# A change to a kernel

A Trainium2 kernel in raw Bass. Each change is traced through the code before it is run; then its result is given, and at the end why.

## The inputs

From the reference program:

~~~python
kernel_name = 'mk_adj_resnorm_d1_adj_256_0024ed'
_drawn_inputs = setup_inputs
def setup_inputs(seed: int = 0):
    np.random.seed(seed)
    _w = jnp.asarray
    def _rec_inputs():
        import jax
        import jax.numpy as jnp
        _gk = jax.random.key(seed)
        x = -0.0002144 + 1 * jax.random.normal(jax.random.fold_in(_gk, 1), (16, 1024, 256), jnp.float32)
        _a = jax.random.bernoulli(jax.random.fold_in(_gk, 2), 0.03125, (16, 1024, 1024))
        _a = jnp.logical_or(_a, jnp.swapaxes(_a, -1, -2))
        _a = jnp.logical_or(_a, jnp.eye(1024, dtype=bool))
        adj = _a.astype(jnp.int32)
        return x, adj
    x, adj = _rec_inputs()
    def _L0_gnn_setup():
        import jax, jax.numpy as jnp
        import numpy as np
        B, N, D, T = (512, 50, 256, 64)
        NEG = -9000000000000000.0
        LRELU_SLOPE = 0.2
        key = jax.random.key(seed)
        k0, k1, k2, k3, k4 = jax.random.split(key, 5)
        hidden = jax.random.normal(k0, (B, N, D), dtype=jnp.float32)
        adj = jax.random.randint(k1, (B, N, N), 0, 6, dtype=jnp.int32)
        A_interval = jax.random.uniform(k2, (B, N, N), dtype=jnp.float32)
        stdv = 1.0 / np.sqrt(D)
        a_rel = jax.random.uniform(k3, (5, D), dtype=jnp.float32, minval=-stdv, maxval=stdv)
        t_rel = jax.random.uniform(k4, (5, T), dtype=jnp.float32, minval=-stdv, maxval=stdv)
        time_w = jnp.asarray(1.0 / 10.0 ** np.linspace(0, 9, T, dtype=np.float32))
        return {'hidden': hidden, 'adj': adj, 'A_interval': A_interval, 'a_rel': a_rel, 't_rel': t_rel, 'time_w': time_w}
    _L0_gnn_all = _L0_gnn_setup()
    _L0_gnn_in = {k: v for k, v in _L0_gnn_all.items() if k in ('a_rel', 't_rel', 'time_w', )}
    del _L0_gnn_all
    return {
        "x": x,
        "adj": adj,
        "L0_gnn_a_rel": _L0_gnn_in["a_rel"],
        "L0_gnn_t_rel": _L0_gnn_in["t_rel"],
        "L0_gnn_time_w": _L0_gnn_in["time_w"],
    }
def setup_inputs(seed=0):
    import zlib
    import numpy as np
    out = dict(_drawn_inputs(seed))
    spreads = {}
    factors = {'L0_gnn_t_rel': 4.969, 'L0_gnn_time_w': 8.0}
    for name, (base, spread) in spreads.items():
        noise = np.random.default_rng([zlib.crc32(name.encode()), seed]).standard_normal(out[name].shape)
        drawn = base * np.exp(spread * noise) if base else spread * noise
        out[name] = jnp.asarray(drawn.astype(out[name].dtype))
    for name, factor in factors.items():
        out[name] = (out[name] * factor).astype(out[name].dtype)
    return out
~~~

## The kernel

This version passes the check below. Parts that the changes do not touch are left out, as marked.

~~~python
import math
from contextlib import ExitStack
import concourse.bass as bass
from concourse import mybir
ALU = mybir.AluOpType
ACT = mybir.ActivationFunctionType
AX_X = mybir.AxisListType.X
F32 = mybir.dt.float32
F32R = mybir.dt.float32r
BF16 = mybir.dt.bfloat16
I32 = mybir.dt.int32
P = 128
BANK = 512
NEG = -9.0e15
SLOPE = 0.2
EPS = 1e-5
MASKED = 2.0 ** 80
SUSPECT = 2.0 ** 78
ROUND = 1.5 * 2.0 ** 23
TWO_PI_HI = 6.28125
TWO_PI_MID = float.fromhex("0x1.fb4p-10")
TWO_PI_LO = 2.0 * math.pi - TWO_PI_HI - TWO_PI_MID
RSQRT_MAGIC = float(0x5F3759DF)
NEWTON_STEPS = 3
NEWTON_OPS = 3 + 3 * NEWTON_STEPS
SETS = [
    [[(1, 0, 2), (0, 0, 1)], [(2, 0, 3)]],
    [[(3, 0, 4)]],
    [[(4, 0, 3)]],
    [[(4, 3, 2)], [(5, 0, 3)]],
    [[(5, 3, 3)], [(6, 0, 4)]],
    [[(6, 4, 3)]],
    [[(7, 0, 4)]],
    [[(7, 4, 4)]],
]
GROUPS = sum(len(s) for s in SETS)
GROUPS_BEFORE = [sum(len(s) for s in SETS[:k]) for k in range(len(SETS))]
GROUPS_TO_ROW = [max(n + 1 for n, g in enumerate(sum(SETS, [])) if any(r == row for r, _, _ in g)) for row in range(8)]
ADJ_SLOTS = 4
PREP = 12
SCORES = 9
PAIR = 16
def triangle(row):
    return (2, 0)[row] if row < 2 else row * (row + 1) // 2
def relation_attention(nc: bass.Bass, x: bass.AP, adj: bass.AP, a_rel: bass.AP, t_rel: bass.AP, time_w: bass.AP,
                       out: bass.AP):
    B, N, D = x.shape
    R, T = t_rel.shape
    TILES = N // P
    ALL = B * TILES
    DC = D // P
    HALVES = N // BANK
    PER = BANK // P
    BLOCKS = triangle(TILES)
    assert TILES == len(SETS) and PAIR == 2 * TILES and ALL % PAIR == 0
    with ExitStack() as ctx:
        def sb(name, shape, dt=F32):
            return ctx.enter_context(nc.sbuf_tensor(name, shape, dt))
        def psum(name, shape):
            return ctx.enter_context(nc.psum_tensor(name, shape, F32))
        def sem(name):
            return ctx.enter_context(nc.semaphore(name))
# ... lines 63 to 71 left out
        x_rows = sb("x_rows", [P, PAIR, D])
# ... lines 73 to 84 left out
        pT_hi = sb("pT_hi", [P, 2, TILES, P], F32R)
        pT_lo = sb("pT_lo", [P, 2, TILES, P], F32R)
        y = sb("y", [P, 2, TILES, D])
        lows = sb("lows", [P, PAIR, 2])
        low = sb("low", [P, PAIR])
        sums = sb("sums", [P, PAIR])
        inv = sb("inv", [P, PAIR])
        stats = sb("stats", [P, PAIR, 6])
        moments = sb("moments", [P, 2, TILES, 2])
        rstd = sb("rstd", [P, 2, TILES])
        shift = sb("shift", [P, 2, TILES])
        newton = sb("newton", [P, TILES])
        extremes = sb("extremes", [P, 2, TILES])
# ... lines 98 to 101 left out
        ps_pT = psum("ps_pT", [P, TILES, P])
        ps_o = psum("ps_o", [P, D])
# ... lines 104 to 126 left out
        out_stored = [sem(f"out_stored_{k}") for k in range(2)]
# ... lines 128 to 141 left out
        low_ready = sem("low_ready")
        probs_ready = sem("probs_ready")
        pT_ready = sem("pT_ready")
        pT_hi_ready = sem("pT_hi_ready")
        pT_lo_ready = sem("pT_lo_ready")
        o_ready = sem("o_ready")
        inv_ready = sem("inv_ready")
        y_ready = sem("y_ready")
        stats_ready = sem("stats_ready")
        moments_ready = sem("moments_ready")
        extremes_step = sem("extremes_step")
        norm_step = sem("norm_step")
        norm_ready = sem("norm_ready")
# ... lines 155 to 181 left out
        g_rstd_step = sem("g_rstd_step")
# ... lines 183 to 186 left out
        def until(engine, semaphore, count, loop, per_pair):
            if loop is not None:
                engine.wait_ge(semaphore, loop * per_pair + count)
            elif count > 0:
                engine.wait_ge(semaphore, count)
        def until_all(engine, loop, *needs):
            if loop is None:
                for semaphore, count, per_pair in needs:
                    until(engine, semaphore, count, loop, per_pair)
                return
            values = [engine.to_reg(loop * per_pair + count) for _, count, per_pair in needs]
            engine.wait_ge(ident_ready, 1)
            for (semaphore, _, _), value in zip(needs, values):
                engine.wait_ge(semaphore, value)
        def steps(engine, step, first, last):
            for q in range(first, PAIR):
                step(q, None)
            with engine.Fori(1, ALL // PAIR - 1) as pair:
                for q in range(PAIR):
                    step(q, pair)
            for q in range(ALL - PAIR, last):
                step(q, None)
        def present(index, loop):
            return loop is not None or 0 <= index < ALL
        block = ctx.enter_context(nc.Block())
        @block.sync
        def _(sp):
            def at(index, loop, size):
                return bass.ds(loop * PAIR + index, size) if loop is not None else slice(index, index + size)
            def load_params():
                with nc.allow_non_contiguous_dma(reason="a few hundred words of parameters, once"):
                    for k in range(DC):
                        sp.dma_start(a_cols[:, k, :], a_rel[:, k * P:(k + 1) * P].rearrange("r d -> d r")).then_inc(params_loaded, 16)
                    sp.dma_start(t_cols[:], t_rel.rearrange("r t -> t r")).then_inc(params_loaded, 16)
                    sp.dma_start(w_col[:], time_w.rearrange("(t a) -> t a", a=1)).then_inc(params_loaded, 16)
            def step(q, loop):
                g = q + PREP + 2
                if g % 2 == 0 and present(g, loop):
                    until(sp, y_ready, g + 2 - PAIR, loop, PAIR)
                    sp.dma_start(x_rows[:, g % PAIR:g % PAIR + 2, :], x_blocks[:, at(g, loop, 2), :]).then_inc(x_loaded[g % PAIR // 2], 16)
                j = q + 5
                if present(j, loop):
                    until(sp, mask_ready, j - ADJ_SLOTS + 1, loop, PAIR)
                    sp.dma_start(adj_rows[:, j % ADJ_SLOTS, :], adj_tiles[:, at(j, loop, 1), :].rearrange("p a j -> p (a j)")).then_inc(adj_loaded[j % ADJ_SLOTS], 16)
                if q % TILES == 6 and present(q - TILES, loop):
                    done = q - 6 - TILES
                    until(sp, applied, done + TILES, loop, PAIR)
                    sp.dma_start(out_blocks[:, at(done, loop, TILES), :], y[:, done // TILES % 2, :, :]).then_inc(out_stored[done // TILES % 2], 16)
            def general():
                with sp.Fori(0, B) as b:
                    sp.dma_start(g_x, x_blocks[:, bass.ds(b * TILES, TILES), :]).then_inc(g_x_loaded, 16)
                    with sp.Fori(0, TILES) as t:
                        sp.dma_start(g_adj, adj_tiles[:, bass.ds(b * TILES + t, 1), :].rearrange("p a j -> p (a j)")).then_inc(g_adj_loaded, 16)
                        sp.wait_ge(g_normed, b * TILES + t + 1)
                        sp.dma_start(out_blocks[:, bass.ds(b * TILES + t, 1), :].rearrange("p a d -> p (a d)"), g_out).then_inc(g_stored, 16)
                sp.wait_ge(g_stored, 16 * ALL)
            for q in range(-PREP - 2, -PREP):
                step(q, None)
            load_params()
            steps(sp, step, -PREP, ALL + TILES - 1)
            for stored in out_stored:
                sp.wait_ge(stored, 8 * B)
            sp.wait_ge(flag_ready, 1)
            with sp.If(sp.value_load(flag[0:1, 0:1]) != 0):
                general()
        @block.gpsimd
        def _(pool):
            pool.memset(ident[:], 0.0).then_inc(ident_zero, 1)
            pool.wait_ge(ident_zero, 1)
            pool.affine_select(out=ident[:], in_=ident[:], compare_op=ALU.not_equal, fill=1.0, base=0,
                               pattern=[[-1, P]], channel_multiplier=1).then_inc(ident_ready, 1)
            def make_mask(j, loop):
                until_all(pool, loop, (adj_loaded[j % ADJ_SLOTS], 16 * (j // ADJ_SLOTS + 1), 16 * PAIR // ADJ_SLOTS), (low_ready, j - 1, PAIR))
                pool.tensor_scalar(mask[:, j % 2, :], adj_rows[:, j % ADJ_SLOTS, :], -1.0, -MASKED, ALU.add, ALU.mult).then_inc(mask_ready, 1)
            def split_x(g, loop):
                half, c = g // TILES % 2, g % TILES
                until_all(pool, loop, (x_loaded[g % PAIR // 2], 16 * (g // PAIR + 1), 16),
                          (o_ready, (g // TILES - 1) * TILES, PAIR))
                pool.tensor_scalar(x_hi[:, half, c, :], x_rows[:, g % PAIR, :], 1.0, 1.0, ALU.mult, ALU.mult).then_inc(x_hi_ready, 1)
                until(pool, x_hi_ready, g + 1, loop, PAIR)
                pool.tensor_tensor(x_lo[:, half, c, :], x_rows[:, g % PAIR, :], x_hi[:, half, c, :].bitcast(F32),
                                   ALU.subtract).then_inc(x_lo_ready, 1)
            def split_ax(g, loop):
                until(pool, ax_hi_ready, g + 1, loop, PAIR)
                pool.tensor_tensor(ax_lo[:, g % TILES, :, :], ax[:, g % 2, :, :], ax_hi[:, g % TILES, :, :].bitcast(F32),
                                   ALU.subtract).then_inc(ax_lo_ready, 1)
            def apply_norm(g, loop):
                half, c = g // TILES % 2, g % TILES
                until_all(pool, loop, (norm_ready, g // TILES + 1, 2))
                pool.tensor_scalar(y[:, half, c, :], y[:, half, c, :], rstd[:, half, c:c + 1], shift[:, half, c:c + 1],
                                   ALU.mult, ALU.add).then_inc(applied, 1)
            def step(q, loop):
                if present(q + 2, loop):
                    make_mask(q + 2, loop)
                if present(q + PREP, loop):
                    split_ax(q + PREP, loop)
                if present(q + TILES, loop):
                    split_x(q + TILES, loop)
                if 1 <= q % TILES <= 4:
                    for g in range(2):
                        g += q - q % TILES - TILES + 2 * (q % TILES - 1)
                        if present(g, loop):
                            apply_norm(g, loop)
            steps(pool, step, -PREP, ALL + TILES - 1)
        @block.scalar
        def _(act):
            act.wait_ge(angles_ready, 1)
            act.activation(phase[:, 1, :], phase[:, 0, :], ACT.Sin).then_inc(cosines_ready, 1)
            def copy_pT(q, loop):
                for h in range(HALVES):
                    until(act, pT_ready, 2 * q + h + 1, loop, 2 * PAIR)
                    if h == 0:
                        until(act, o_ready, q - 1, loop, PAIR)
                    act.activation(pT_hi[:, q % 2, h * PER:(h + 1) * PER, :], ps_pT[:, h * PER:(h + 1) * PER, :],
                                   ACT.Copy).then_inc(pT_hi_ready, 1)
            def slopes(s, loop):
                for k, group in enumerate(SETS[s % TILES]):
# ... lines 304 to 307 left out
                    act.activation(slope[:, n % 2, 0:width], ps_scores[:, n % 2, 0:width], ACT.Identity,
                                   bias=neg_c[:, 1:2], scale=SLOPE).then_inc(slope_ready, 1)
            def copy_xT(g, loop):
                until(act, xT_ready, g + 1, loop, PAIR)
                until(act, group_multiplied, (g // TILES - 1) * GROUPS, loop, 2 * GROUPS)
                c = g % TILES * P
                act.activation(xT_hi[:, g // TILES % 2, :, c:c + P], ps_x[:], ACT.Copy).then_inc(xT_hi_ready, 1)
            def exponentials(q, loop):
                until(act, low_ready, q + 1, loop, PAIR)
                act.activation(probs[:, q % 2, :], probs[:, q % 2, :], ACT.Exp, bias=low[:, q % PAIR:q % PAIR + 1],
                               scale=-1.0, accum_out=sums[:, q % PAIR:q % PAIR + 1]).then_inc(probs_ready, 1)
            def copy_ax(g, loop):
                until(act, ax_ready, g + 1, loop, PAIR)
                until(act, group_multiplied, (g // TILES - 1) * GROUPS + GROUPS_TO_ROW[g % TILES], loop, 2 * GROUPS)
                act.activation(ax_hi[:, g % TILES, :, :], ax[:, g % 2, :, :], ACT.Copy).then_inc(ax_hi_ready, 1)
            def step(q, loop):
                if present(q, loop):
                    copy_pT(q, loop)
                if present(q + PREP, loop):
                    copy_xT(q + PREP, loop)
                if present(q + 1, loop):
                    exponentials(q + 1, loop)
                if present(q + PREP, loop):
                    copy_ax(q + PREP, loop)
                if q == -SCORES:
                    act.wait_ge(c_ready, 3)
                if present(q + SCORES, loop):
                    slopes(q + SCORES, loop)
            def general():
                with act.Fori(0, B) as b:
                    for k in range(DC):
                        for h in range(HALVES):
                            act.wait_ge(g_xT_ready, b * (DC * HALVES) + (k * HALVES + h + 1))
                            act.activation(g_xT[:, k, h * BANK:(h + 1) * BANK],
                                           ps_pT[:, h * PER:(h + 1) * PER, :].rearrange("p c i -> p (c i)"),
                                           ACT.Copy).then_inc(g_xT_copied, 1)
                    with act.Fori(0, TILES) as t:
                        g = b * TILES + t
                        for r in range(R):
                            act.wait_ge(g_scores_ready, g * R + (r + 1))
                            if r > 0:
                                act.wait_ge(g_leaky_ready, g * R + r)
                            act.activation(g_biased, ps_sT[:], ACT.Identity, bias=c_all[:, r:r + 1]).then_inc(g_biased_ready, 1)
                        act.wait_ge(g_low_ready, g + 1)
                        act.activation(g_alpha, g_alpha, ACT.Exp, bias=low[:, 0:1], accum_out=sums[:, 0:1]).then_inc(g_probs_ready, 1)
                        act.wait_ge(g_pT_ready, g + 1)
                        act.activation(g_pT, ps_pT[:], ACT.Copy).then_inc(g_pT_copied, 1)
            steps(act, step, -PREP, ALL)
            act.wait_ge(flag_ready, 1)
            with act.If(act.value_load(flag[0:1, 0:1]) != 0):
                general()
        @block.vector
        def _(dve):
            def newton_rsqrt(after, result, value, tmp):
                after(dve.tensor_scalar(value, value, EPS, None, ALU.add))
                after(dve.tensor_scalar(result.bitcast(I32), value.bitcast(I32), 1, None, ALU.logical_shift_right))
                after(dve.tensor_scalar(result.bitcast(I32), result.bitcast(I32), -1.0, RSQRT_MAGIC, ALU.mult, ALU.add))
                for _ in range(NEWTON_STEPS):
                    after(dve.tensor_tensor(tmp, result, result, ALU.mult))
                    after(dve.scalar_tensor_tensor(out=tmp, in0=tmp, scalar=-0.5, in1=value, op0=ALU.mult, op1=ALU.mult))
                    after(dve.scalar_tensor_tensor(out=result, in0=tmp, scalar=1.5, in1=result, op0=ALU.add, op1=ALU.mult))
            def parameters():
                dve.memset(ones[:], 1.0).then_inc(setup_step, 1)
                dve.memset(extremes[:], 0.0).then_inc(setup_step, 1)
                for r in range(R):
                    dve.memset(phase[:, 2, r:r + 1], float(r + 1)).then_inc(setup_step, 1)
                count = R + 2
                dve.wait_ge(setup_step, count)
                dve.wait_ge(params_loaded, 16 * (DC + 2))
                def after(instruction):
                    nonlocal count
                    count += 1
                    instruction.then_inc(setup_step, 1)
                    dve.wait_ge(setup_step, count)
                for k in range(DC):
                    after(dve.tensor_scalar(neg_a[:, k, :], ones[:], a_cols[:, k, 0:1], -1.0, ALU.mult, ALU.mult))
                angle, turns = phase[:, 0, :], phase[:, 1, :]
                after(dve.tensor_scalar(angle, phase[:, 2, :], w_col[:, 0:1], None, ALU.mult))
                after(dve.tensor_scalar(turns, angle, 1.0 / (2.0 * math.pi), ROUND, ALU.mult, ALU.add))
                after(dve.tensor_scalar(turns, turns, -ROUND, None, ALU.add))
                for part in (TWO_PI_HI, TWO_PI_MID, TWO_PI_LO):
                    after(dve.scalar_tensor_tensor(out=angle, in0=turns, scalar=-part, in1=angle, op0=ALU.mult, op1=ALU.add))
                after(dve.scalar_tensor_tensor(out=angle, in0=angle, scalar=-1.0, in1=angle, op0=ALU.mult, op1=ALU.max))
                dve.tensor_scalar(angle, angle, -1.0, math.pi / 2, ALU.mult, ALU.add).then_inc(angles_ready, 1)
            def time_terms():
                dve.wait_ge(cosines_ready, 1)
                dve.tensor_tensor(phase[:, 3, :], phase[:, 1, :], t_cols[:], ALU.mult).then_inc(time_terms_ready, 1)
                dve.wait_ge(c_summed, 1)
                dve.tensor_copy(c_all[:], ps_o[:, 0:R]).then_inc(c_ready, 1)
                dve.wait_ge(c_ready, 1)
                dve.tensor_scalar(neg_c[:, 0:1], c_all[:, 0:1], -1.0, None, ALU.mult).then_inc(c_ready, 1)
                dve.tensor_scalar(neg_c[:, 1:2], c_all[:, 0:1], -SLOPE, None, ALU.mult).then_inc(c_ready, 1)
                dve.wait_ge(c_ready, 3)
            def lower_pT(q, loop):
                for h in range(HALVES):
                    c = slice(h * PER, (h + 1) * PER)
                    until(dve, pT_hi_ready, 2 * q + h + 1, loop, 2 * PAIR)
                    dve.tensor_tensor(pT_lo[:, q % 2, c, :], ps_pT[:, c, :], pT_hi[:, q % 2, c, :].bitcast(F32),
                                      ALU.subtract).then_inc(pT_lo_ready, 1)
            def mask_scores(q, loop):
                t, slot = q % TILES, q % PAIR
                split = (t + 1) * P
                until_all(dve, loop, (mask_ready, q + 1, PAIR), (group_stored, (q // TILES + 1) * GROUPS, 2 * GROUPS),
                          (pT_ready, 2 * q - 2, 2 * PAIR))
                own = scores[:, q // TILES % 2, triangle(t):triangle(t) + t + 1, :].rearrange("p c i -> p (c i)")
                first = dve.tensor_tensor_reduce(out=probs[:, q % 2, 0:split], in0=own, in1=mask[:, q % 2, 0:split],
                                                 scale=1.0, scalar=3.0e38, op0=ALU.add, op1=ALU.min,
                                                 accum_out=lows[:, slot, 0:1] if t < TILES - 1 else low[:, slot:slot + 1])
                if t == TILES - 1:
                    first.then_inc(low_ready, 1)
                    return
                until_all(dve, loop, (sT_ready, q // TILES * (TILES - 1) + t + 1, 2 * (TILES - 1)))
                dve.tensor_tensor_reduce(out=probs[:, q % 2, split:N], in0=ps_sT[:, split:N], in1=mask[:, q % 2, split:N],
                                         scale=1.0, scalar=3.0e38, op0=ALU.add, op1=ALU.min,
                                         accum_out=lows[:, slot, 1:2]).then_inc(masked_part, 1)
                until(dve, masked_part, q // TILES * (TILES - 1) + t + 1, loop, 2 * (TILES - 1))
                dve.tensor_tensor(low[:, slot:slot + 1], lows[:, slot, 0:1], lows[:, slot, 1:2], ALU.min).then_inc(low_ready, 1)
            def store_scores(s, loop):
                for k, group in enumerate(SETS[s % TILES]):
                    n = s // TILES * GROUPS + GROUPS_BEFORE[s % TILES] + k
                    row, column, _ = group[0]
                    count = sum(count for _, _, count in group)
                    place = triangle(row) + column
                    until(dve, slope_ready, n + 1, loop, 2 * GROUPS)
                    dve.scalar_tensor_tensor(out=scores[:, s // TILES % 2, place:place + count, :].rearrange("p c i -> p (c i)"),
                                             in0=ps_scores[:, n % 2, 0:count * P], scalar=neg_c[:, 0:1],
                                             in1=slope[:, n % 2, 0:count * P], op0=ALU.add, op1=ALU.min).then_inc(group_stored, 1)
            def scale_x(g, loop):
                c = g % TILES * P
                until(dve, xT_hi_ready, g + 1, loop, PAIR)
                until(dve, ax_lo_ready, g - 1, loop, PAIR)
                dve.tensor_tensor(ax[:, g % 2, :, :], ps_x[:], neg_a[:], ALU.mult).then_inc(ax_ready, 1)
                dve.tensor_tensor(xT_lo[:, g // TILES % 2, :, c:c + P], ps_x[:],
                                  xT_hi[:, g // TILES % 2, :, c:c + P].bitcast(F32), ALU.subtract).then_inc(xT_lo_ready, 1)
            def residual(q, loop):
                half, t, slot = q // TILES % 2, q % TILES, q % PAIR
                until(dve, probs_ready, q + 1, loop, PAIR)
                dve.reciprocal(inv[:, slot:slot + 1], sums[:, slot:slot + 1]).then_inc(inv_ready, 1)
                until(dve, inv_ready, q + 1, loop, PAIR)
                until(dve, o_ready, q + 1, loop, PAIR)
                if t == 0:
                    until(dve, out_stored[half], 16 * (q // PAIR), loop, 16)
                dve.scalar_tensor_tensor(out=y[:, half, t, :], in0=ps_o[:], scalar=inv[:, slot:slot + 1],
                                         in1=x_rows[:, slot, :], op0=ALU.mult, op1=ALU.add).then_inc(y_ready, 1)
            def row_moments(q, loop):
                half, t, slot = q // TILES % 2, q % TILES, q % PAIR
                until(dve, y_ready, q + 1, loop, PAIR)
                dve.bn_stats(stats[:, slot, :], y[:, half, t, :]).then_inc(stats_ready, 1)
                until_all(dve, loop, (stats_ready, q + 1, PAIR))
                dve.bn_aggr(moments[:, half, t, :], stats[:, slot, :]).then_inc(moments_ready, 1)
            def normalisers(n, loop):
                half = n % 2
                until(dve, moments_ready, (n + 1) * TILES, loop, PAIR)
                done = n * (NEWTON_OPS + 1)
                def after(instruction):
                    nonlocal done
                    done += 1
                    instruction.then_inc(norm_step, 1)
                    until(dve, norm_step, done, loop, 2 * (NEWTON_OPS + 1))
                newton_rsqrt(after, rstd[:, half, :], moments[:, half, :, 1], newton[:])
                after(dve.scalar_tensor_tensor(out=shift[:, half, :], in0=moments[:, half, :, 0], scalar=-1.0,
                                               in1=rstd[:, half, :], op0=ALU.mult, op1=ALU.mult))
                for k, op in enumerate((ALU.min, ALU.max)):
                    until(dve, extremes_step, 2 * n + k, loop, 4)
                    dve.tensor_tensor(extremes[:, k, :], extremes[:, k, :], low[:, half * TILES:(half + 1) * TILES],
                                      op).then_inc(extremes_step, 1)
                dve.engine_nop().then_inc(norm_ready, 1)
            def step(q, loop):
                if q == -SCORES - 1:
                    time_terms()
                if present(q + 1, loop):
                    mask_scores(q + 1, loop)
                if present(q, loop):
                    lower_pT(q, loop)
                if present(q + PREP, loop):
                    scale_x(q + PREP, loop)
                if present(q - 1, loop):
                    residual(q - 1, loop)
                    row_moments(q - 1, loop)
                if present(q + SCORES, loop):
                    store_scores(q + SCORES, loop)
                if q % TILES == 0 and present(q - TILES, loop):
                    normalisers(q // TILES - 1, loop)
            def raise_flag():
                dve.wait_ge(extremes_step, 2 * B)
                dve.tensor_reduce(suspect[:, 0:1], extremes[:, 0, :], AX_X, ALU.min).then_inc(suspect_step, 1)
                dve.tensor_reduce(suspect[:, 1:2], extremes[:, 1, :], AX_X, ALU.max).then_inc(suspect_step, 1)
                dve.wait_ge(suspect_step, 2)
                dve.tensor_scalar(suspect[:, 0:1], suspect[:, 0:1], -1.0, None, ALU.mult).then_inc(suspect_step, 1)
                dve.wait_ge(suspect_step, 3)
                dve.tensor_tensor(suspect[:, 2:3], suspect[:, 0:1], suspect[:, 1:2], ALU.max).then_inc(suspect_step, 1)
                dve.wait_ge(suspect_step, 4)
                dve.tensor_scalar(suspect[:, 3:4], suspect[:, 2:3], SUSPECT, None, ALU.is_ge).then_inc(suspect_ready, 1)
                dve.wait_ge(suspects_summed, 1)
                dve.tensor_copy(flag[:], ps_x[0:1, 0, 0:1]).then_inc(flag_ready, 1)
            def general():
                with dve.Fori(0, B) as b:
                    with dve.Fori(0, TILES) as t:
                        g = b * TILES + t
                        dve.wait_ge(g_xT_copied, b * (DC * HALVES) + DC * HALVES)
                        for r in range(R):
                            for k in range(DC):
                                last = dve.tensor_scalar(g_ax[:, r, k, :], g_xT[:, k, bass.ds(t * P, P)], a_cols[:, k, r:r + 1],
                                                         None, ALU.mult)
                        last.then_inc(g_ax_ready, 1)
                        dve.memset(g_alpha, NEG).then_inc(g_cleared, 1)
                        dve.wait_ge(g_cleared, g + 1)
                        dve.wait_ge(g_adj_loaded, g * 16 + 16)
                        for r in range(R):
                            if r > 0:
                                dve.wait_ge(g_selected, g * R + r)
                            dve.tensor_scalar(g_is_rel, g_adj, float(r + 1), None, ALU.is_equal).then_inc(g_is_rel_ready, 1)
                            dve.wait_ge(g_biased_ready, g * R + (r + 1))
                            dve.scalar_tensor_tensor(out=g_leaky, in0=g_biased, scalar=SLOPE, in1=g_biased,
                                                     op0=ALU.mult, op1=ALU.max).then_inc(g_leaky_ready, 1)
                            dve.wait_ge(ident_ready, 1)
                            dve.wait_ge(g_leaky_ready, g * R + (r + 1))
                            dve.wait_ge(g_is_rel_ready, g * R + (r + 1))
                            dve.copy_predicated(g_alpha, g_is_rel, g_leaky).then_inc(g_selected, 1)
                        dve.wait_ge(g_selected, g * R + R)
                        dve.tensor_reduce(inv[:, 0:1], g_alpha, AX_X, ALU.max).then_inc(g_peak, 1)
                        dve.wait_ge(g_peak, g + 1)
                        dve.tensor_scalar(low[:, 0:1], inv[:, 0:1], -1.0, None, ALU.mult).then_inc(g_low_ready, 1)
                        dve.wait_ge(g_probs_ready, g + 1)
                        dve.reciprocal(inv[:, 1:2], sums[:, 0:1]).then_inc(g_inv_ready, 1)
                        dve.wait_ge(g_inv_ready, g + 1)
                        dve.wait_ge(g_o_ready, g + 1)
                        dve.scalar_tensor_tensor(out=g_y, in0=ps_o[:], scalar=inv[:, 1:2],
                                                 in1=g_x[:, bass.ds(t, 1), :].rearrange("p a d -> p (a d)"),
                                                 op0=ALU.mult, op1=ALU.add).then_inc(g_y_ready, 1)
                        dve.wait_ge(g_y_ready, g + 1)
                        dve.bn_stats(stats[:, 0, :], g_y).then_inc(g_stats_ready, 1)
                        dve.wait_ge(ident_ready, 1)
                        dve.wait_ge(g_stats_ready, g + 1)
                        dve.bn_aggr(moments[:, 0, 0, :], stats[:, 0, :]).then_inc(g_moments_ready, 1)
                        dve.wait_ge(g_moments_ready, g + 1)
                        done = 0
                        def after(instruction):
                            nonlocal done
                            done += 1
                            instruction.then_inc(g_rstd_step, 1)
                            dve.wait_ge(g_rstd_step, g * NEWTON_OPS + done)
                        newton_rsqrt(after, rstd[:, 0, 0:1], moments[:, 0, 0, 1:2], newton[:, 0:1])
                        dve.tensor_scalar(g_out, g_y, moments[:, 0, 0, 0:1], rstd[:, 0, 0:1], ALU.subtract, ALU.mult).then_inc(g_normed, 1)
                        dve.wait_ge(g_stored, g * 16 + 16)
            parameters()
            steps(dve, step, -PREP, ALL + 1)
            raise_flag()
            dve.wait_ge(flag_ready, 1)
            with dve.If(dve.value_load(flag[0:1, 0:1]) != 0):
                for stored in out_stored:
                    dve.wait_ge(stored, 8 * B)
                general()
        @block.tensor
        def _(pe):
# ... lines 563 to 598 left out
            def transpose_x(g, loop):
                until(pe, x_loaded[g % PAIR // 2], 16 * (g // PAIR + 1), loop, 16)
                until(pe, xT_lo_ready, g, loop, PAIR)
                for d in range(DC):
                    last = pe.transpose(ps_x[:, d, :], x_rows[:, g % PAIR, d * P:(d + 1) * P], ident[:])
                last.then_inc(xT_ready, 1)
            def attend(q, loop):
                half = q // TILES % 2
                until(pe, x_lo_ready, (q // TILES + 1) * TILES, loop, PAIR)
                until(pe, y_ready, q, loop, PAIR)
                for c in range(TILES):
                    if c % PER == 0:
                        until(pe, pT_lo_ready, 2 * q + c // PER + 1, loop, 2 * PAIR)
                    for m, (left, right) in enumerate(((pT_hi, x_hi), (pT_hi, x_lo), (pT_lo, x_hi))):
                        last = pe.matmul(ps_o[:], left[:, q % 2, c, :], right[:, half, c, :],
                                         start=(c == 0 and m == 0), stop=(c == TILES - 1 and m == 2))
                last.then_inc(o_ready, 1)
            def step(q, loop):
                if q == -SCORES - 1:
                    pe.wait_ge(time_terms_ready, 1)
                    pe.matmul(ps_o[:, 0:R], ones[0:T, :], phase[:, 3, :], start=True, stop=True).then_inc(c_summed, 1)
                if present(q + 1, loop):
                    transpose_scores(q + 1, loop)
                if present(q, loop):
                    transpose_probs(q, loop)
                if present(q + PREP, loop):
                    transpose_x(q + PREP, loop)
                if present(q - 1, loop):
                    attend(q - 1, loop)
                if present(q + SCORES, loop):
                    multiply_scores(q + SCORES, loop)
            def general():
                with pe.Fori(0, B) as b:
                    pe.wait_ge(g_x_loaded, b * 16 + 16)
                    for k in range(DC):
                        for h in range(HALVES):
                            if k + h > 0:
                                pe.wait_ge(g_xT_copied, b * (DC * HALVES) + (k * HALVES + h))
                            for c in range(h * PER, (h + 1) * PER):
                                last = pe.transpose(ps_pT[:, c, :], g_x[:, c, k * P:(k + 1) * P], ident[:])
                            last.then_inc(g_xT_ready, 1)
                    with pe.Fori(0, TILES) as t:
                        g = b * TILES + t
                        pe.wait_ge(g_ax_ready, g + 1)
                        for r in range(R):
                            if r > 0:
                                pe.wait_ge(g_biased_ready, g * R + r)
                            for h in range(HALVES):
                                for k in range(DC):
                                    last = pe.matmul(ps_sT[:, h * BANK:(h + 1) * BANK], g_ax[:, r, k, :],
                                                     g_xT[:, k, h * BANK:(h + 1) * BANK], start=(k == 0), stop=(k == DC - 1))
                            last.then_inc(g_scores_ready, 1)
                        pe.wait_ge(g_probs_ready, g + 1)
                        for c in range(TILES):
                            last = pe.transpose(ps_pT[:, c, :], g_alpha[:, c * P:(c + 1) * P], ident[:])
                        last.then_inc(g_pT_ready, 1)
                        pe.wait_ge(g_pT_copied, g + 1)
                        for c in range(TILES):
                            last = pe.matmul(ps_o[:], g_pT[:, c, :], g_x[:, c, :], start=(c == 0), stop=(c == TILES - 1))
                        last.then_inc(g_o_ready, 1)
# ... lines 659 to 664 left out
_INS = ["x", "adj", "L0_gnn_a_rel", "L0_gnn_t_rel", "L0_gnn_time_w"]
def kernel(**inputs):
# ... lines 667 to 672 left out
    for name in _INS:
        a = _np.ascontiguousarray(inputs[name])
        arrays[f"in_{name}_dram"] = a
        args.append(nc.dram_tensor(f"in_{name}_dram", a.shape, _mybir.dt.from_np(a.dtype), kind="ExternalInput").ap())
    shape = tuple(inputs["x"].shape)
    args.append(nc.dram_tensor("out_0_dram", shape, _mybir.dt.float32, kind="ExternalOutput").ap())
# ... lines 679 to 682 left out
~~~

## The check

Each version is built for the chip and then run in the instruction-level simulator with its race detector on. The run must end, and the outputs must be finite and agree with the reference within bounds. A version can fail by a data race, a semaphore race, a deadlock, NaN or inf, wrong values, a read of memory that it has not written, or a refusal by the build. The simulator fills memory that was never written with NaN and refuses most reads of bytes that still belong to an earlier tile.

## Change 1, to the kernel above

~~~diff
--- before.py
+++ after.py
@@ -23,6 +23,7 @@
 RSQRT_MAGIC = float(0x5F3759DF)
 NEWTON_STEPS = 3
 NEWTON_OPS = 3 + 3 * NEWTON_STEPS
+PLACES = 7
 SETS = [
     [[(1, 0, 2), (0, 0, 1)], [(2, 0, 3)]],
     [[(3, 0, 4)]],
@@ -37,6 +38,7 @@
 GROUPS_BEFORE = [sum(len(s) for s in SETS[:k]) for k in range(len(SETS))]
 GROUPS_TO_ROW = [max(n + 1 for n, g in enumerate(sum(SETS, [])) if any(r == row for r, _, _ in g)) for row in range(8)]
 ADJ_SLOTS = 4
+APPLIED = [(), (), (), (), (0, 1, 2), (3, 4, 5), (6, 7), ()]
 PREP = 12
 SCORES = 9
 PAIR = 16
@@ -145,6 +147,7 @@
         pT_hi_ready = sem("pT_hi_ready")
         pT_lo_ready = sem("pT_lo_ready")
         o_ready = sem("o_ready")
+        o_scaled = sem("o_scaled")
         inv_ready = sem("inv_ready")
         y_ready = sem("y_ready")
         stats_ready = sem("stats_ready")
@@ -228,8 +231,8 @@
                 if present(j, loop):
                     until(sp, mask_ready, j - ADJ_SLOTS + 1, loop, PAIR)
                     sp.dma_start(adj_rows[:, j % ADJ_SLOTS, :], adj_tiles[:, at(j, loop, 1), :].rearrange("p a j -> p (a j)")).then_inc(adj_loaded[j % ADJ_SLOTS], 16)
-                if q % TILES == 6 and present(q - TILES, loop):
-                    done = q - 6 - TILES
+                if q % TILES == TILES - 1 and present(q + 1 - 2 * TILES, loop):
+                    done = q + 1 - 2 * TILES
                     until(sp, applied, done + TILES, loop, PAIR)
                     sp.dma_start(out_blocks[:, at(done, loop, TILES), :], y[:, done // TILES % 2, :, :]).then_inc(out_stored[done // TILES % 2], 16)
             def general():
@@ -243,7 +246,7 @@
             for q in range(-PREP - 2, -PREP):
                 step(q, None)
             load_params()
-            steps(sp, step, -PREP, ALL + TILES - 1)
+            steps(sp, step, -PREP, ALL + TILES)
             for stored in out_stored:
                 sp.wait_ge(stored, 8 * B)
             sp.wait_ge(flag_ready, 1)
@@ -270,6 +273,10 @@
                 until(pool, ax_hi_ready, g + 1, loop, PAIR)
                 pool.tensor_tensor(ax_lo[:, g % TILES, :, :], ax[:, g % 2, :, :], ax_hi[:, g % TILES, :, :].bitcast(F32),
                                    ALU.subtract).then_inc(ax_lo_ready, 1)
+            def add_x(q, loop):
+                until(pool, o_scaled, q + 1, loop, PAIR)
+                pool.tensor_tensor(y[:, q // TILES % 2, q % TILES, :], y[:, q // TILES % 2, q % TILES, :], x_rows[:, q % PAIR, :],
+                                   ALU.add).then_inc(y_ready, 1)
             def apply_norm(g, loop):
                 half, c = g // TILES % 2, g % TILES
                 until_all(pool, loop, (norm_ready, g // TILES + 1, 2))
@@ -282,11 +289,12 @@
                     split_ax(q + PREP, loop)
                 if present(q + TILES, loop):
                     split_x(q + TILES, loop)
-                if 1 <= q % TILES <= 4:
-                    for g in range(2):
-                        g += q - q % TILES - TILES + 2 * (q % TILES - 1)
-                        if present(g, loop):
-                            apply_norm(g, loop)
+                if present(q - 1, loop):
+                    add_x(q - 1, loop)
+                for c in APPLIED[q % TILES]:
+                    g = q - q % TILES - TILES + c
+                    if present(g, loop):
+                        apply_norm(g, loop)
             steps(pool, step, -PREP, ALL + TILES - 1)
         @block.scalar
         def _(act):
@@ -320,6 +328,13 @@
                 until(act, ax_ready, g + 1, loop, PAIR)
                 until(act, group_multiplied, (g // TILES - 1) * GROUPS + GROUPS_TO_ROW[g % TILES], loop, 2 * GROUPS)
                 act.activation(ax_hi[:, g % TILES, :, :], ax[:, g % 2, :, :], ACT.Copy).then_inc(ax_hi_ready, 1)
+            def scale_o(q, loop):
+                until(act, inv_ready, q + 1, loop, PAIR)
+                until(act, o_ready, q + 1, loop, PAIR)
+                if q % TILES == 0:
+                    until(act, out_stored[q // TILES % 2], 16 * (q // PAIR), loop, 16)
+                act.activation(y[:, q // TILES % 2, q % TILES, :], ps_o[:], ACT.Copy,
+                               scale=inv[:, q % PAIR:q % PAIR + 1]).then_inc(o_scaled, 1)
             def step(q, loop):
                 if present(q, loop):
                     copy_pT(q, loop)
@@ -329,6 +344,8 @@
                     exponentials(q + 1, loop)
                 if present(q + PREP, loop):
                     copy_ax(q + PREP, loop)
+                if present(q - 1, loop):
+                    scale_o(q - 1, loop)
                 if q == -SCORES:
                     act.wait_ge(c_ready, 3)
                 if present(q + SCORES, loop):
@@ -352,20 +369,24 @@
                         act.activation(g_alpha, g_alpha, ACT.Exp, bias=low[:, 0:1], accum_out=sums[:, 0:1]).then_inc(g_probs_ready, 1)
                         act.wait_ge(g_pT_ready, g + 1)
                         act.activation(g_pT, ps_pT[:], ACT.Copy).then_inc(g_pT_copied, 1)
-            steps(act, step, -PREP, ALL)
+            steps(act, step, -PREP, ALL + 1)
             act.wait_ge(flag_ready, 1)
             with act.If(act.value_load(flag[0:1, 0:1]) != 0):
                 general()
         @block.vector
         def _(dve):
-            def newton_rsqrt(after, result, value, tmp):
-                after(dve.tensor_scalar(value, value, EPS, None, ALU.add))
-                after(dve.tensor_scalar(result.bitcast(I32), value.bitcast(I32), 1, None, ALU.logical_shift_right))
-                after(dve.tensor_scalar(result.bitcast(I32), result.bitcast(I32), -1.0, RSQRT_MAGIC, ALU.mult, ALU.add))
-                for _ in range(NEWTON_STEPS):
-                    after(dve.tensor_tensor(tmp, result, result, ALU.mult))
-                    after(dve.scalar_tensor_tensor(out=tmp, in0=tmp, scalar=-0.5, in1=value, op0=ALU.mult, op1=ALU.mult))
-                    after(dve.scalar_tensor_tensor(out=result, in0=tmp, scalar=1.5, in1=result, op0=ALU.add, op1=ALU.mult))
+            def newton_rsqrt(k, result, value, tmp):
+                if k == 0:
+                    return dve.tensor_scalar(value, value, EPS, None, ALU.add)
+                if k == 1:
+                    return dve.tensor_scalar(result.bitcast(I32), value.bitcast(I32), 1, None, ALU.logical_shift_right)
+                if k == 2:
+                    return dve.tensor_scalar(result.bitcast(I32), result.bitcast(I32), -1.0, RSQRT_MAGIC, ALU.mult, ALU.add)
+                if k % 3 == 0:
+                    return dve.tensor_tensor(tmp, result, result, ALU.mult)
+                if k % 3 == 1:
+                    return dve.scalar_tensor_tensor(out=tmp, in0=tmp, scalar=-0.5, in1=value, op0=ALU.mult, op1=ALU.mult)
+                return dve.scalar_tensor_tensor(out=result, in0=tmp, scalar=1.5, in1=result, op0=ALU.add, op1=ALU.mult)
             def parameters():
                 dve.memset(ones[:], 1.0).then_inc(setup_step, 1)
                 dve.memset(extremes[:], 0.0).then_inc(setup_step, 1)
@@ -398,12 +419,11 @@
                 dve.tensor_scalar(neg_c[:, 0:1], c_all[:, 0:1], -1.0, None, ALU.mult).then_inc(c_ready, 1)
                 dve.tensor_scalar(neg_c[:, 1:2], c_all[:, 0:1], -SLOPE, None, ALU.mult).then_inc(c_ready, 1)
                 dve.wait_ge(c_ready, 3)
-            def lower_pT(q, loop):
-                for h in range(HALVES):
-                    c = slice(h * PER, (h + 1) * PER)
-                    until(dve, pT_hi_ready, 2 * q + h + 1, loop, 2 * PAIR)
-                    dve.tensor_tensor(pT_lo[:, q % 2, c, :], ps_pT[:, c, :], pT_hi[:, q % 2, c, :].bitcast(F32),
-                                      ALU.subtract).then_inc(pT_lo_ready, 1)
+            def lower_pT(q, h, loop):
+                c = slice(h * PER, (h + 1) * PER)
+                until(dve, pT_hi_ready, 2 * q + h + 1, loop, 2 * PAIR)
+                dve.tensor_tensor(pT_lo[:, q % 2, c, :], ps_pT[:, c, :], pT_hi[:, q % 2, c, :].bitcast(F32),
+                                  ALU.subtract).then_inc(pT_lo_ready, 1)
             def mask_scores(q, loop):
                 t, slot = q % TILES, q % PAIR
                 split = (t + 1) * P
@@ -420,6 +440,10 @@
                 dve.tensor_tensor_reduce(out=probs[:, q % 2, split:N], in0=ps_sT[:, split:N], in1=mask[:, q % 2, split:N],
                                          scale=1.0, scalar=3.0e38, op0=ALU.add, op1=ALU.min,
                                          accum_out=lows[:, slot, 1:2]).then_inc(masked_part, 1)
+            def join_lows(q, loop):
+                t, slot = q % TILES, q % PAIR
+                if t == TILES - 1:
+                    return
                 until(dve, masked_part, q // TILES * (TILES - 1) + t + 1, loop, 2 * (TILES - 1))
                 dve.tensor_tensor(low[:, slot:slot + 1], lows[:, slot, 0:1], lows[:, slot, 1:2], ALU.min).then_inc(low_ready, 1)
             def store_scores(s, loop):
@@ -439,55 +463,66 @@
                 dve.tensor_tensor(ax[:, g % 2, :, :], ps_x[:], neg_a[:], ALU.mult).then_inc(ax_ready, 1)
                 dve.tensor_tensor(xT_lo[:, g // TILES % 2, :, c:c + P], ps_x[:],
                                   xT_hi[:, g // TILES % 2, :, c:c + P].bitcast(F32), ALU.subtract).then_inc(xT_lo_ready, 1)
-            def residual(q, loop):
-                half, t, slot = q // TILES % 2, q % TILES, q % PAIR
+            def invert(q, loop):
                 until(dve, probs_ready, q + 1, loop, PAIR)
-                dve.reciprocal(inv[:, slot:slot + 1], sums[:, slot:slot + 1]).then_inc(inv_ready, 1)
-                until(dve, inv_ready, q + 1, loop, PAIR)
-                until(dve, o_ready, q + 1, loop, PAIR)
-                if t == 0:
-                    until(dve, out_stored[half], 16 * (q // PAIR), loop, 16)
-                dve.scalar_tensor_tensor(out=y[:, half, t, :], in0=ps_o[:], scalar=inv[:, slot:slot + 1],
-                                         in1=x_rows[:, slot, :], op0=ALU.mult, op1=ALU.add).then_inc(y_ready, 1)
+                dve.reciprocal(inv[:, q % PAIR:q % PAIR + 1], sums[:, q % PAIR:q % PAIR + 1]).then_inc(inv_ready, 1)
+            def row_stats(q, loop):
+                until(dve, y_ready, q + 1, loop, PAIR)
+                dve.bn_stats(stats[:, q % PAIR, :], y[:, q // TILES % 2, q % TILES, :]).then_inc(stats_ready, 1)
             def row_moments(q, loop):
-                half, t, slot = q // TILES % 2, q % TILES, q % PAIR
-                until(dve, y_ready, q + 1, loop, PAIR)
-                dve.bn_stats(stats[:, slot, :], y[:, half, t, :]).then_inc(stats_ready, 1)
                 until_all(dve, loop, (stats_ready, q + 1, PAIR))
-                dve.bn_aggr(moments[:, half, t, :], stats[:, slot, :]).then_inc(moments_ready, 1)
-            def normalisers(n, loop):
+                dve.bn_aggr(moments[:, q // TILES % 2, q % TILES, :], stats[:, q % PAIR, :]).then_inc(moments_ready, 1)
+            def normaliser(q, place, loop):
+                k = (q % TILES - 2) * PLACES + place
+                n = q // TILES - 1
+                if not 0 <= k <= NEWTON_OPS or not present(n * TILES, loop):
+                    return
                 half = n % 2
-                until(dve, moments_ready, (n + 1) * TILES, loop, PAIR)
-                done = n * (NEWTON_OPS + 1)
-                def after(instruction):
-                    nonlocal done
-                    done += 1
-                    instruction.then_inc(norm_step, 1)
-                    until(dve, norm_step, done, loop, 2 * (NEWTON_OPS + 1))
-                newton_rsqrt(after, rstd[:, half, :], moments[:, half, :, 1], newton[:])
-                after(dve.scalar_tensor_tensor(out=shift[:, half, :], in0=moments[:, half, :, 0], scalar=-1.0,
-                                               in1=rstd[:, half, :], op0=ALU.mult, op1=ALU.mult))
+                mean, var = moments[:, half, :, 0], moments[:, half, :, 1]
+                if k == 0:
+                    until(dve, moments_ready, (n + 1) * TILES, loop, PAIR)
+                else:
+                    until(dve, norm_step, n * NEWTON_OPS + k, loop, 2 * NEWTON_OPS)
+                if k < NEWTON_OPS:
+                    newton_rsqrt(k, rstd[:, half, :], var, newton[:]).then_inc(norm_step, 1)
+                else:
+                    dve.scalar_tensor_tensor(out=shift[:, half, :], in0=mean, scalar=-1.0, in1=rstd[:, half, :],
+                                             op0=ALU.mult, op1=ALU.mult).then_inc(norm_ready, 1)
+            def batch_extremes(n, loop):
                 for k, op in enumerate((ALU.min, ALU.max)):
-                    until(dve, extremes_step, 2 * n + k, loop, 4)
-                    dve.tensor_tensor(extremes[:, k, :], extremes[:, k, :], low[:, half * TILES:(half + 1) * TILES],
+                    until(dve, extremes_step, 2 * n + k - 1, loop, 4)
+                    dve.tensor_tensor(extremes[:, k, :], extremes[:, k, :], low[:, n % 2 * TILES:(n % 2 + 1) * TILES],
                                       op).then_inc(extremes_step, 1)
-                dve.engine_nop().then_inc(norm_ready, 1)
             def step(q, loop):
                 if q == -SCORES - 1:
                     time_terms()
                 if present(q + 1, loop):
                     mask_scores(q + 1, loop)
+                normaliser(q, 0, loop)
                 if present(q, loop):
-                    lower_pT(q, loop)
+                    invert(q, loop)
+                if present(q + 1, loop):
+                    join_lows(q + 1, loop)
+                normaliser(q, 1, loop)
+                if present(q, loop):
+                    lower_pT(q, 0, loop)
+                normaliser(q, 2, loop)
+                if present(q, loop):
+                    lower_pT(q, 1, loop)
+                normaliser(q, 3, loop)
                 if present(q + PREP, loop):
                     scale_x(q + PREP, loop)
-                if present(q - 1, loop):
-                    residual(q - 1, loop)
-                    row_moments(q - 1, loop)
+                normaliser(q, 4, loop)
+                if present(q - 2, loop):
+                    row_stats(q - 2, loop)
+                normaliser(q, 5, loop)
                 if present(q + SCORES, loop):
                     store_scores(q + SCORES, loop)
-                if q % TILES == 0 and present(q - TILES, loop):
-                    normalisers(q // TILES - 1, loop)
+                normaliser(q, 6, loop)
+                if present(q - 2, loop):
+                    row_moments(q - 2, loop)
+                if q % TILES == 4 and present(q - 4 - TILES, loop):
+                    batch_extremes(q // TILES - 1, loop)
             def raise_flag():
                 dve.wait_ge(extremes_step, 2 * B)
                 dve.tensor_reduce(suspect[:, 0:1], extremes[:, 0, :], AX_X, ALU.min).then_inc(suspect_step, 1)
@@ -541,17 +576,13 @@
                         dve.wait_ge(g_stats_ready, g + 1)
                         dve.bn_aggr(moments[:, 0, 0, :], stats[:, 0, :]).then_inc(g_moments_ready, 1)
                         dve.wait_ge(g_moments_ready, g + 1)
-                        done = 0
-                        def after(instruction):
-                            nonlocal done
-                            done += 1
-                            instruction.then_inc(g_rstd_step, 1)
-                            dve.wait_ge(g_rstd_step, g * NEWTON_OPS + done)
-                        newton_rsqrt(after, rstd[:, 0, 0:1], moments[:, 0, 0, 1:2], newton[:, 0:1])
+                        for k in range(NEWTON_OPS):
+                            newton_rsqrt(k, rstd[:, 0, 0:1], moments[:, 0, 0, 1:2], newton[:, 0:1]).then_inc(g_rstd_step, 1)
+                            dve.wait_ge(g_rstd_step, g * NEWTON_OPS + (k + 1))
                         dve.tensor_scalar(g_out, g_y, moments[:, 0, 0, 0:1], rstd[:, 0, 0:1], ALU.subtract, ALU.mult).then_inc(g_normed, 1)
                         dve.wait_ge(g_stored, g * 16 + 16)
             parameters()
-            steps(dve, step, -PREP, ALL + 1)
+            steps(dve, step, -PREP, ALL + 5)
             raise_flag()
             dve.wait_ge(flag_ready, 1)
             with dve.If(dve.value_load(flag[0:1, 0:1]) != 0):
@@ -605,7 +636,7 @@
             def attend(q, loop):
                 half = q // TILES % 2
                 until(pe, x_lo_ready, (q // TILES + 1) * TILES, loop, PAIR)
-                until(pe, y_ready, q, loop, PAIR)
+                until(pe, o_scaled, q, loop, PAIR)
                 for c in range(TILES):
                     if c % PER == 0:
                         until(pe, pT_lo_ready, 2 * q + c // PER + 1, loop, 2 * PAIR)
~~~

### Trace

1. The diff, in order.
   - Constants `PLACES = 7` and `APPLIED`; semaphore `o_scaled`.
   - SP: the store moves from q%8==6 to q%8==7, and its range ends at ALL+8.
   - Pool: `add_x` (y, x_rows, increments `y_ready`); `apply_norm` moves to q%8 = 4, 5, 6.
   - ACT: `scale_o` (ps_o, inv, y, waits on `out_stored`); range ALL+1.
   - DVE: `newton_rsqrt` is indexed by k; `lower_pT` is split by h; `join_lows` is split off; `residual` becomes `invert`; `row_stats` and `row_moments` move one step later; `normaliser` is spread over steps; `batch_extremes` is new; `engine_nop` is gone; range ALL+5.
   - General path: the same Newton steps in a plain loop.
   - PE: `attend` waits on `o_scaled` instead of `y_ready`.

2. Sizes: B=16, TILES=8, ALL=128, PAIR=16. The prologue runs q=-12..15, the loop covers 16..111, and the epilogue starts at 112.

3. SP store. `done = q + 1 - 2 * TILES`: q=15 gives 0 and q=135 gives 120, the last batch; range end 136 includes it. In the loop q=7 gives -8, so the block is loop*16-8, y half (-1)%2=1, `applied` wait loop*16+0. For loop=1 that is batch 1 and 16 applications, which is consistent.

4. Applications. Pool q=12 gives g = 12-4-8+c = 0, 1, 2; q=13 gives 3, 4, 5; q=14 gives 6, 7. That is `applied` 8 by Pool step 14, before SP step 15. The last ones fall at q=132, 133, 134, and the Pool range ends at 135 exclusive. Order stays 0..7.

5. `normaliser`: k=(q%8-2)*7+place. q=10 gives k=0..6; q=11 gives k=7..12 at places 0..5, and place 6 gives 13, rejected. q%8=1 gives at most -1. All 13 operations run once. k=3..11 by k%3 are multiply, -0.5, 1.5 in three rounds, as before. Waits: k waits for `norm_step` n*12+k, and the batch makes 12 increments, so each read-after-write on DVE is covered (the Trainium skill's Vector engine page says the drain alone does not make one safe). k=12 waits for 12n+12 and increments `norm_ready`, so Pool's wait for n+1 implies rstd and shift are complete. In the loop, q=2 has n=-1, half 1, base loop*24-12, which is right. In the prologue q=2 gives `present(-8)` false.

6. Does k=0 see complete moments? `row_moments(7)` runs at DVE step 9, and k=0 at step 10 waits for `moments_ready` 8. The last is `row_moments(127)` at q=129, then normaliser at 130 and 131, within 133. Each row's `bn_stats` is followed by the `stats_ready` wait, and `apply_norm` waits for the later `norm_ready`, so Pool's in-place y write cannot pass a read of y.

7. Are rstd, shift and moments rewritten too early? Batch 2 rewrites moments at step 18 after `y_ready` 17. That comes from `add_x(16)`, after `scale_o(16)`, which waited for `out_stored[0]` 16, a store that waited for `applied` 8. Those applications had consumed rstd and shift. Ordered by semaphores.

8. y writes. `scale_o(16)` overwrites half 0 and waits, at t==0, for `16 * (q // PAIR)` = 16; in the loop the value is loop*16. Half 1 at q=24 needs one store of batch 1, issued at SP step 23. Rows t>0 follow on the same engine. `add_x` waits for `o_scaled` q+1 before reading y, and its x_rows slot was already awaited by the same queue in `split_x`.

9. inv: `invert(q)` waits for `probs_ready` q+1, and ACT waits for `inv_ready` q+1. `invert(q+16)` overwrites the slot after `probs_ready` q+17, later on ACT than `scale_o(q)`. Operands: a [128,1] scale pointer is an ACTIVATE operand on the Trainium skill's ScalarE page, ACT may read PSUM, and Pool's `add_x` touches SBUF alone.

10. ps_o: its reader is now ACT. `attend(q)` waits for `o_scaled` q, so tile q-1 was read. The early DVE read into c_all precedes the first `pT_lo_ready` that `attend(0)` needs.

11. Removed with `residual`: the DVE wait for `o_ready`. Does `lower_pT(q)` now overwrite pT_lo[q%2] while `attend(q-2)` reads it? It waits for `pT_hi_ready` 2q+1, and `copy_pT(q)` at h==0 first waits for `o_ready` q-1, which is `attend(q-2)` finished. The second half follows the first. The order survives through ACT.

12. x_rows: the load of g=16 waits for `y_ready` 2, now from Pool after `add_x(1)` read slot 1. PE's transposes and `split_x` of those slots precede `o_ready`, hence `o_scaled`. No early overwrite.

13. `join_lows` is called after `invert(q)`. `masked_part` still orders both minima; t==7 returns and its increment comes from `first`, once. make_mask's `low_ready` j-1 still means tile j-2 was consumed.

14. Extremes. Batch 0 at q=12 waits for -1 and 0, both skipped; the memset was awaited in `parameters`. Batch n, k=0 waits for 2n-1, exactly the previous min; k=1 waits for 2n, the previous max. In the loop n=-1 gives loop*4-3, correct for batch 2*loop-1. low slots 0..7 are read at step 12 and next written at step 15; their producers were confirmed through `probs_ready` in `invert`. The last is q=132, total 32 = 2*B, so `raise_flag` proceeds.

15. Deadlock around a middle step q. DVE `invert(q)` needs ACT step q-1 `exponentials(q)`, which needs `join_lows(q)` at DVE step q-1. ACT `exponentials(q+1)` needs DVE `join_lows(q+1)`, before `lower_pT(q)`, so no cycle there. ACT `scale_o(q-1)` needs `attend(q-1)` at PE step q, which needs pT_lo from DVE step q-1 and `scale_o(q-2)`. Pool `add_x(q-1)` needs that `scale_o`. DVE `row_stats(q-2)` needs Pool step q-1. Pool step 12 needs `norm_ready` from DVE step 11, which needs Pool step 10 at most. SP's load of g=28 at step 14 needs `add_x(13)` at Pool step 14, and PE uses it at step 16. `scale_o(16)` at ACT step 17 needs SP step 15. No edge points to a later step, and those within one step close no cycle.

16. Left out, partly: `multiply_scores`, `slopes`, `transpose_probs`, `transpose_scores` and the buffer declarations. The printed changes are not checked against their text. The general path keeps g*12+k+1 after each Newton operation.

17. Forecast: the riskiest new access is DVE's pT_lo write without its own `o_ready` wait, closed by `until(act, o_ready, q - 1, ...)` in `copy_pT`. No fault was found, so a pass is expected; the remaining doubt is the unprinted code.

Verdict before the run: it passes the check (chance of passing: 88 in 100).

### Result

The version passed the check.

## Why change 1 passed

A near version deadlocked:

~~~text
DeadlockException: Deadlock detected!
simulate(): machine quiescent with 29 timeline(s) still parked — deadlock:
  core 0 I-1183: parked on SemWait { wait: SyncWait { sync_type: semaphore, id: 150, ant_name: Some("norm_ready"), wait_mode: sem_ge_imm, wait_value: Some(16), wait_reg: None }, receive_overhead_ns: 35 }
  core 0 I-2338: parked on SemWait { wait: SyncWait { sync_type: semaphore, id: 155, ant_name: Some("flag_ready"), wait_mode: sem_ge_imm, wait_value: Some(1), wait_reg: None }, receive_overhead_ns: 4 }
[cut]
~~~

From that version to this one:

~~~diff
--- before.py
+++ after.py
@@ -507,5 +507,6 @@
                 if present(q, loop):
                     lower_pT(q, 0, loop)
-                    normaliser(q, 2, loop)
+                normaliser(q, 2, loop)
+                if present(q, loop):
                     lower_pT(q, 1, loop)
                 normaliser(q, 3, loop)
~~~

The spread of one batch's Newton chain over two DVE steps could break most easily at the last batch. For n = 15, `normaliser` runs at q = 130 and 131, where `present(q, loop)` is already false because ALL is 128. The line that keeps it right is `normaliser(q, 2, loop)` standing outside `if present(q, loop):`. The function has its own test, `present(n * TILES, loop)`, which is true for 120, so all 13 operations run.

In the near version that call was nested under `present(q, loop)`, so k = 2 at q = 130 was skipped. Operations 0 and 1 bring `norm_step` to 182. Operation 3 waits for 15 * 12 + 3 = 183, which nothing supplies, and DVE stops. `norm_ready` stays at 15. That fits the message: I-1183 is parked on `norm_ready` 16, likely Pool's `apply_norm` for batch 15, and I-2338 waits for `flag_ready` 1, which DVE raises only after its steps. The DVE wait itself is not in the printed part of the message.

The deciding rule comes from the code: a wait counts every operation of the batch, so a guard may drop none of them. Earlier batches did not show the fault, because q is present for them. The near version's behaviour on a chip is not run; a wait with no increment left would hang there too.

The trace in hindsight. The forecast was right. Steps 5 and 6 decided it: 13 operations, 12 `norm_step` increments per batch, and the last batch at q = 130 and 131 within the DVE range ending at 133. They counted the calls correctly but never said that these calls must stay outside `present(q, loop)`, the point the near version isolates.

The result settles, for the simulator, the doubt in step 16 about the left-out lines, among them `multiply_scores` and `transpose_probs`, on which the trace rested without seeing them. The `pT_lo` order in step 11 holds by `until(act, o_ready, q - 1, loop, PAIR)` in `copy_pT`.

To carry over. When a change spreads a counted chain of one batch over later pipeline steps, run the last batch by hand and check that each call is guarded by its own batch's presence, not by that of the tile whose step it shares.
